# A change to a kernel

A Trainium2 kernel in raw Bass. Each change is traced through the code before it is run; then its result is given, and at the end why.

## The inputs

From the reference program:

~~~python
kernel_name = 'mk_macaron_d2_jaxref_r8_463be0'
~~~

The reference program's inputs, by name, type and shape:

~~~text
L0_attn_x: float32 [1, 1024, 512]
L0_attn_bv_q: float32 [4, 128]
L0_attn_bv_k: float32 [4, 128]
L0_attn_bv_v: float32 [4, 128]
L0_ffn_Wq: float32 [64, 512]
L0_ffn_Wr: float32 [48, 64]
L0_ffn_aux_keys: float32 [128, 64]
L0_ffn_aux_values: float32 [128, 512]
L0_ffn_Wvd: float32 [32, 512]
L0_ffn_Wvu: float32 [512, 32]
L0_ffn_Wu1: float32 [128, 512]
L0_ffn_bu1: float32 [128]
L0_ffn_Wu2: float32 [1, 128]
L0_ffn_bu2: float32 [1]
L0_ffn_gate_w1: float32 []
L0_ffn_gate_bias: float32 []
L0_ffn_log_rel: float32 [128]
L1_attn_wq: float32 [512, 512]
L1_attn_wk: float32 [512, 512]
L1_attn_wv: float32 [512, 512]
L1_attn_wo: float32 [512, 512]
L1_ffn_gate_w: float32 [8, 512]
L1_ffn_w1: float32 [8, 800, 512]
L1_ffn_w2: float32 [8, 512, 800]
L1_ffn_w3: float32 [8, 800, 512]
~~~

## The kernel

This version passes the check below. Parts that the changes do not touch are left out, as marked.

~~~python
from contextlib import ExitStack
import numpy as np
import concourse.bass as bass
from concourse import mybir
ALU = mybir.AluOpType
ACT = mybir.ActivationFunctionType
AX = mybir.AxisListType
F32 = mybir.dt.float32
BF16 = mybir.dt.bfloat16
U32 = mybir.dt.uint32
P = 128
T, D = 1024, 512
NT = T // P
C = D // P
HT_ = T // 2
BOT, RDIM, NSLOT, VB = 64, 48, 128, 32
NH0 = 4
NH1, HD1 = 32, 16
GH = 4
NG = NH1 // GH
SLOTS = 6
KS = SLOTS * HD1
VC = HD1 + 1
HP = HD1 // 2
QRING = 4
NE, FF, TOPK = 8, 800, 2
NBLK = (T * TOPK + NE * (P - 1)) // P
NPAIR = [NBLK - NBLK // 2, NBLK // 2]
FH = FF // 2
FC = FF // P
FR = FF - FC * P
EPS = 1e-5
NEG = -1.0e30
HOLE = -3.0e38
PSUM_F = 512
def macaron_program(nc, A, out, stages=6):
    ctx = ExitStack()
    with ctx:
        def sb(name, shape, dt=F32):
            return ctx.enter_context(nc.sbuf_tensor(name, shape, dt))
        def sem(name):
            return ctx.enter_context(nc.semaphore(name))
        X = sb("X", [P, NT, D])
        H = sb("H", [P, NT, D])
        HT = sb("HT", [P, C, T])
# ... lines 46 to 54 left out
        STAT = sb("STAT", [P, NT, 6])
        MV = sb("MV", [P, NT, 2])
        RS = sb("RS", [P, NT])
        VE = sb("VE", [P, NT])
        MH = sb("MH", [P, NT])
# ... lines 60 to 65 left out
        LR = sb("LR", [P, NSLOT])
        MK = sb("MK", [BOT, 2 * NSLOT])
        U = sb("U", [NSLOT, D])
        QKB = sb("QKB", [P, NH0])
        VBR = sb("VBR", [P, D])
        gateT = sb("gateT", [P, C, NE])
        ARENA_F = 36000
# ... lines 73 to 89 left out
        PS = ctx.enter_context(nc.psum_tensor("PS", [P, 8, PSUM_F], F32))
# ... lines 91 to 100 left out
        def S(name):
            if name not in sems:
                sems[name] = sem(name)
            return sems[name]
        counts = {"dve": 0, "act": 0, "pool": 0}
        def chain(eng, key, s):
            def link(ins):
                counts[key] += 1
                ins.then_inc(s, 1)
                eng.wait_ge(s, counts[key])
                return ins
            return link
        def end_stage(eng, k, engines=4):
            eng.drain().then_inc(stage_end, 1)
            eng.wait_ge(stage_end, engines * (k + 1))
        SL = ["ffn0", "attn0", "ffn0", "moe", "attn1", "moe"][:stages]
# ... lines 117 to 131 left out
        ROTD = take([2 * NT, P])
        ROTR = arena[0:1, ARENA_F - D - 2 * T:ARENA_F - D]
        ZERO = arena[:, ARENA_F - D:ARENA_F]
        take = carve()
        XH = take([NT, D])
        qT = take([T], parts=BOT)
        gT = take([T])
        SCR = take([NT, NSLOT])
        ATT = take([NT, NSLOT])
        REP = take([NT, NSLOT])
        EW = take([NT, NSLOT])
        EWT = take([NT, P])
        M8 = take([NT, 8])
        NMX = take([NT])
        SM = take([NT])
        VH, LV, NORM, SGL, UN, GT, GM, RSM = (take([NT]) for _ in range(8))
        ML = take([1])
        take = carve()
        HST = take([C, T])
# ... lines 151 to 156 left out
        XB = take([2, D])
        XBT = take([C, P])
        SG = take([2, FH])
        AC = take([FF])
        ACT_T = take([FC, P])
        ACT_R = take([P], parts=FR)
        YB = take([2, D])
        LGT = take([T], parts=NE)
        RT = sb("RT", [P, 1500])
        rt = [0]
        def rtake(shape, dt=F32, parts=P):
            n = int(np.prod(shape))
            ap = RT[0:parts, rt[0]:rt[0] + n]
            rt[0] += n
            assert rt[0] <= 1500
            if dt != F32:
                ap = ap.bitcast(dt)
            if len(shape) > 1:
                names = "abcdefg"[:len(shape)]
                ap = ap.rearrange(f"p ({' '.join(names)}) -> p {' '.join(names)}",
                                  **{k: v for k, v in zip(names, shape)})
            return ap
        LG = rtake([NT, NE])
        PR = rtake([NT, NE])
        LMX = rtake([NT])
        LSM = rtake([NT])
        V8 = rtake([NT, 8])
        I8 = rtake([NT, 8], U32)
        IF = rtake([NT, 2])
        WT = rtake([NT, 2])
        WS = rtake([NT])
        OH = rtake([NT, 2, NE])
        MM = rtake([NT, NE])
        OFF = rtake([NT + 1, NE])
        NB8 = rtake([NE, 8])
        BB = rtake([NE + 1])
        NBK = rtake([NE])
        POSE = rtake([NT, NE])
        POSK = rtake([NT, 2, NE])
        POSF = rtake([NT, 2])
        POS = rtake([NT, 2], U32)
        EBC = rtake([NBLK, NE], parts=1)
        EBF = rtake([NBLK], parts=1)
        EB = rtake([NBLK], U32, parts=1)
# ... lines 201 to 203 left out
        XG = nc.dram_tensor("xg_scratch", [NBLK * P, D], F32, kind="Internal").ap()
        YG = nc.dram_tensor("yg_scratch", [NBLK * P, D], F32, kind="Internal").ap()
        take = carve()
        QT = take([QRING, GH, T], BF16)
        KT = take([QRING, GH, T], BF16)
        WQKV = take([3, C, D])
        CS = take([2, T])
        VAW = NH1 * VC + (32 - VC)
        VA = take([NT, VAW])
        TR = take([2, HT_])
        RO = take([2, 2, HT_])
        PARTS = take([2, 6, HT_], BF16)
        MST = take([T], BF16)
        MP = take([2, GH, NT])
        NM = take([NT, GH])
        M3 = take([NT, GH, 3], BF16)
        REC = take([4 * GH])
        PB = WQKV.rearrange("p n c d -> p (n c d)").rearrange("p (a h t) -> p a h t", a=3, h=GH)
        WO = CS.rearrange("p n t -> p (n t)").rearrange("p (c d) -> p c d", c=C)
        OT = HT[:, 0, :].rearrange("p (a t) -> p a t", a=2)
        OTM = H
        OTT = HT
        CSD = nc.dram_tensor("cs_scratch", [1, 2 * T], F32, kind="Internal").ap()
        SPD = nc.dram_tensor("split_scratch", [2, 6, 2, P, T], BF16, kind="Internal").ap()
        block = ctx.enter_context(nc.Block())
        def cols(J, i):
            return max(J * HT_, i * P), (J + 1) * HT_
        STEPS0 = [(h, J, i) for h in range(NH0) for J in range(2) for i in range(4 * J + 4)]
        SMALL_LOADS = [
            (ident, "ident"), (identb, "identb"), (mask_ts, "mask_ts"), (mask_st, "mask_st"),
# ... lines 234 to 238 left out
        def sp_init(eng):
            for i in range(NT):
                eng.dma_start(X[:, i, :], A["x"][i * P:(i + 1) * P, :]).then_inc(s_xin, 16)
            for dst, name in SMALL_LOADS:
                eng.dma_start(dst if isinstance(dst, bass.AP) else dst[:], A[name]).then_inc(s_const, 16)
            eng.wait_ge(S("s_zero"), 1)
            for b in range(NBLK):
                eng.dma_start(XG[b * P:(b + 1) * P, :], ZERO).then_inc(S("s_fill"), 16)
            eng.wait_ge(S("s_rotr"), 1)
            eng.dma_start(CSD, ROTR).then_inc(S("s_csd"), 16)
        N_CONST = 16 * len(SMALL_LOADS)
        def dve_init(eng, link):
# ... lines 251 to 253 left out
            eng.wait_ge(s_const, N_CONST)
            link(eng.scalar_tensor_tensor(b_abs, binds, -1.0, binds, ALU.mult, ALU.max))
            link(eng.tensor_reduce(b_alpha, b_abs, AX.X, ALU.add))
            link(eng.tensor_scalar(b_alpha, b_alpha, 1.0 / P, None, ALU.mult))
            link(eng.tensor_scalar(b_abs, binds, 0.0, 2.0, ALU.is_ge, ALU.mult))
            link(eng.tensor_scalar(b_abs, b_abs, 1.0, None, ALU.subtract))
            for n in range(3):
                link(eng.scalar_tensor_tensor(b_hard[:, n, :], b_abs[:, n, :], b_alpha[:, n:n + 1], binds[:, n, :],
# ... lines 262 to 277 left out
        def pool_init(eng):
            eng.wait_ge(s_const, N_CONST)
            for n, rows in ((0, cosv), (1, sinv)):
                for i in range(NT):
                    ins = eng.tensor_scalar(ROTD[:, NT * n + i, :], ident[:], rows[:, i:i + 1], None, ALU.mult)
            ins.then_inc(S("s_rotd"), 1)
# ... lines 284 to 322 left out
        def pool_front(eng, link, k):
            if k == 0:
                link(eng.memset(MH[:], -0.5))
            for J in range(2):
                eng.wait_ge(s_moments, 2 * k + J + 1)
                link(eng.tensor_scalar(VE[:, 4 * J:4 * J + 4], MV[:, 4 * J:4 * J + 4, 1], EPS, None, ALU.add))
                eng.tensor_tensor(RS[:, 4 * J:4 * J + 4], VE[:, 4 * J:4 * J + 4], MH[:, 4 * J:4 * J + 4],
                                  ALU.pow).then_inc(s_rstd, 1)
        def pe_front(eng, k):
            for i in range(NT):
                eng.wait_ge(s_h, NT * k + i + 1)
                if i >= 2:
                    eng.wait_ge(s_ht, NT * k + i - 1)
                for c in range(C):
                    tr = eng.transpose(PS[:, i % 2, c * P:(c + 1) * P], H[:, i, c * P:(c + 1) * P], ident[:])
                tr.then_inc(s_tr, 1)
        def act_front(eng, k):
            for i in range(NT):
                eng.wait_ge(s_tr, NT * k + i + 1)
                eng.copy(HT[:, :, i * P:(i + 1) * P],
                         PS[:, i % 2, :].rearrange("p (c t) -> p c t", c=C)).then_inc(s_ht, 1)
# ... lines 344 to 392 left out
        def dve_ffn0(eng, link, k, f):
# ... lines 394 to 401 left out
            for J in range(2):
                eng.wait_ge(S("s_q"), 2 * f + J + 1)
                eng.tensor_copy(qT[:, J * HT_:(J + 1) * HT_], PS[0:BOT, 2 + 2 * J, :]).then_inc(S("s_qc"), 1)
            for i in range(NT):
                eng.wait_ge(S("s_sc"), NT * f + i + 1)
# ... lines 407 to 417 left out
            link(eng.tensor_tensor(ATT, ATT, REP, ALU.add))
            eng.tensor_reduce(NMX, ATT, AX.X, ALU.max, negate=True).then_inc(S("s_nmx"), 1)
            for i in range(NT):
                ins = eng.scalar_tensor_tensor(XH[:, i, :], H[:, i, :], 0.5, X[:, i, :], ALU.mult, ALU.add)
# ... lines 422 to 433 left out
            link(eng.tensor_scalar(UN, UN, 0.5, 1.0 / 1.5, ALU.subtract, ALU.mult))
            eng.tensor_scalar(UN, UN, 0.0, 1.0, ALU.max, ALU.min).then_inc(S("s_un"), 1)
            link(eng.reciprocal(RSM, SM))
            eng.wait_ge(S("s_gt"), f + 1)
# ... lines 438 to 475 left out
        def act_attn0(eng, link, k):
            for n, (h, J, i) in enumerate(STEPS0):
                a, b = cols(J, i)
                eng.wait_ge(S("s_s0"), n + 1)
                if n >= 4:
                    eng.wait_ge(S("s_av0"), n - 3)
                eng.activation(AT0[:, n % 4, 0:b - a], PS[:, 2 + n % 4, 0:b - a], ACT.Sigmoid,
                               scale=4.0 * P ** -0.5).then_inc(S("s_a0"), 1)
        def dve_attn0(eng, link, k):
            eng.wait_ge(s_ht, NT * k + NT)
            for h in range(NH0):
                eng.tensor_scalar(HST[:, h, :], HT[:, h, :], QKB[:, h:h + 1], None, ALU.mult).then_inc(S("s_hst"), 1)
            done = 0
            for h in range(NH0):
# ... lines 490 to 506 left out
        assert NBLK % 2 == 1
        def over_blocks(eng, body):
            for u in range(2):
                body(0, u, True, False)
            with eng.Fori(1, NB2 - 1) as n:
                for u in range(2):
                    body(n, u, False, False)
            body(NB2 - 1, 0, False, True)
        def sp_moe(eng, k, f):
            eng.wait_ge(S("s_eb"), f + 1)
            def weights(n, u, b):
                e = eng.value_load(EB[0:1, bass.ds(b, 1)], min_val=0, max_val=NE - 1)
                if not isinstance(n, int) or n >= 1:
                    eng.wait_ge(S("m_h"), 2 * (f * NBLK + b - 2) + 2)
                eng.dma_start(W13[:, u].rearrange("p m c f -> p (m c f)"),
                              A["w13"][bass.ds(e, 1)].rearrange("e p m c f -> p (e m c f)")).then_inc(w13_in[u], 16)
                if not isinstance(n, int) or n >= 1:
                    eng.wait_ge(S("m_y"), f * NBLK + b - 1)
                eng.dma_start(W2A[:, u].rearrange("p c d -> p (c d)"),
                              A["w2a"][bass.ds(e, 1)].rearrange("e p c d -> p (e c d)")).then_inc(w2_in[u], 16)
                eng.dma_start(W2B[:, u], A["w2b"][bass.ds(e, 1)].rearrange("e p d -> p (e d)")).then_inc(w2_in[u], 16)
            def rows_in(n, u, b):
                if not isinstance(n, int) or n >= 1:
                    eng.wait_ge(S("m_xtr"), f * NBLK + b - 1)
                eng.dma_start(XB[:, u], XG[bass.ds(b * P, P), :]).then_inc(xg_in[u], 16)
# ... lines 532 to 542 left out
        def pool_moe(eng, link, k, f):
# ... lines 544 to 546 left out
            for i in range(NT):
                for j in range(TOPK):
                    eng.indirect_dma_start(XG[:, :], bass.IndirectOffsetOnAxis(ap=POS[:, i, j:j + 1], axis=0),
                                           H[:, i, :], None).then_inc(S("s_scat"), 16)
            for u in range(2):
                eng.wait_ge(y_out[u], 16 * NPAIR[u] * (f + 1))
            for i in range(NT):
                for j, dst in ((0, YG0), (1, YG1)):
                    eng.indirect_dma_start(dst[:, i, :], None, YG[:, :],
                                           bass.IndirectOffsetOnAxis(ap=POS[:, i, j:j + 1], axis=0)).then_inc(yg_in[i], 16)
        yg_in = [sem(f"yg_in{i}") for i in range(NT)]
        def pe_moe(eng, k, f):
# ... lines 559 to 573 left out
            def turn_rows(n, u):
                eng.wait_ge(xg_in[u], 16 * (NPAIR[u] * f + n + 1))
                for c in range(C):
                    tr = eng.transpose(PS[:, 6, c * P:(c + 1) * P], XB[:, u, c * P:(c + 1) * P], ident[:])
                tr.then_inc(S("m_xtr"), 1)
            def hidden(B, u, hf, chunks, first):
                if chunks[0] == 0 and not first:
                    eng.wait_ge(S("m_act"), 2 * B + hf - 1)
                for c in chunks:
                    for m in range(2):
                        mm = eng.matmul(PS[:, 2 * hf + m, 0:FH], XBT[:, c, :], W13[:, u, m, c, hf * FH:(hf + 1) * FH],
                                        start=(c == 0), stop=(c == C - 1))
                if chunks[-1] == C - 1:
                    mm.then_inc(S("m_h"), 1)
            def body(n, u, first, last):
                B = f * NBLK + 2 * n + u
# ... lines 590 to 617 left out
        def act_moe(eng, link, k, f):
            eng.wait_ge(S("s_lmx"), f + 1)
            eng.activation(PR, LG, ACT.Exp).then_inc(S("s_pr"), 1)
            def rows_out(B):
                eng.wait_ge(S("m_xtr"), B + 1)
                eng.copy(XBT, PS[:, 6, :].rearrange("p (c t) -> p c t", c=C)).then_inc(S("m_xt"), 1)
            def body(n, u, first, last):
                B = f * NBLK + 2 * n + u
# ... lines 626 to 641 left out
        def dve_moe(eng, link, k, f):
            for J in range(2):
                eng.wait_ge(S("s_lgt"), 2 * f + J + 1)
                eng.tensor_copy(LGT[:, J * HT_:(J + 1) * HT_], PS[0:NE, 2 + J, :]).then_inc(S("s_lgtc"), 1)
            eng.wait_ge(S("s_lg"), f + 1)
            lg = PS[:, 4, 0:NT * NE].rearrange("p (a b) -> p a b", a=NT)
# ... lines 648 to 660 left out
            link(eng.tensor_tensor(WT, V8[:, :, 0:TOPK], WS.unsqueeze(2).broadcast_to([P, NT, TOPK]), ALU.mult))
            link(eng.tensor_scalar(WT, WT, 0.5, None, ALU.mult))
            link(eng.tensor_copy(IF, I8[:, :, 0:TOPK]))
            four = [P, NT, TOPK, NE]
# ... lines 665 to 676 left out
            for e in range(NE):
                link(eng.tensor_tensor(BB[:, e + 1:e + 2], BB[:, e:e + 1], NBK[:, e:e + 1], ALU.add))
            link(eng.tensor_scalar(NBK, BB[:, 0:NE], float(P), None, ALU.mult))
            link(eng.tensor_tensor(POSE, PS[:, 5, 0:NT * NE].rearrange("p (a b) -> p a b", a=NT), OFF[:, 0:NT, :], ALU.add))
            link(eng.tensor_tensor(POSE, POSE, NBK.unsqueeze(1).broadcast_to([P, NT, NE]), ALU.add))
# ... lines 682 to 686 left out
            link(eng.tensor_reduce(EBF, EBC, AX.X, ALU.add))
            link(eng.tensor_scalar(EBF, EBF, NE - 1.0, None, ALU.min))
            eng.tensor_copy(EB, EBF).then_inc(S("s_eb"), 1)
            def body(n, u, first, last):
                B = f * NBLK + 2 * n + u
                for hf in range(2):
                    eng.wait_ge(S("m_sg"), 2 * B + hf + 1)
                    eng.tensor_tensor(AC[:, hf * FH:(hf + 1) * FH], SG[:, hf, :], PS[:, 2 * hf + 1, 0:FH],
                                      ALU.mult).then_inc(S("m_act"), 1)
                    if hf == 0:
                        eng.wait_ge(S("m_t0"), B + 1)
                        eng.tensor_copy(ACT_T[:, 0:3, :],
                                        PS[:, 4, 0:3 * P].rearrange("p (c t) -> p c t", c=3)).then_inc(S("m_t0c"), 1)
            over_blocks(eng, body)
            for i in range(NT):
                eng.wait_ge(yg_in[i], 16 * TOPK * (f + 1))
                link(eng.scalar_tensor_tensor(X[:, i, :], YG0[:, i, :], WT[:, i, 0:1], X[:, i, :], ALU.mult, ALU.add))
                ins = eng.scalar_tensor_tensor(X[:, i, :], YG1[:, i, :], WT[:, i, 1:2], X[:, i, :], ALU.mult, ALU.add)
            link(ins)
        QSLOT = (0, 0, 1, 1, 0, 2)
        KSLOT = (0, 1, 0, 1, 2, 0)
        SCALE1 = HD1 ** -0.5
        WORK = [("qk", 1, 0, 0), ("qk", 1, 0, 1), ("qk", 0, 0, 0), ("qk", 0, 0, 1),
                ("v", 0), ("v", 1), ("v", 2), ("v", 3),
                ("v", 4), ("qk", 1, 1, 0), ("v", 5), ("qk", 1, 1, 1),
                ("v", 6), ("qk", 0, 1, 0), ("v", 7), ("qk", 0, 1, 1)]
        QK_AT = [w for w, it in enumerate(WORK) if it[0] == "qk"]
        STEPS1 = [(J, i) for J in range(2) for i in range(4 * J + 4)]
        def plan_attn1():
            def weave(a, b):
                cut = [len(b) * m // len(a) for m in range(len(a) + 1)]
                return [u for n, x in enumerate(a) for u in [x] + b[cut[n]:cut[n + 1]]]
            def project(w):
                return [("pm", w, j) for j in range(8 if WORK[w][0] == "qk" else 4)]
            def maxima(g):
                mine = [("max", g, h, i) for h in range(GH) for i in range(NT)]
                return mine + [("shift", g)]
            plan = []
            for w in range(4):
                plan += project(w) + [("rope", w)]
                if w >= 1:
                    plan += [("r1", w - 1), ("p3", w - 1), ("sw", w - 1)]
            plan += [("r1", 3), ("p3", 3), ("sw", 3)] + [("ld", g) for g in range(4)]
            for w in range(4, 8):
                plan += project(w) + [("vc", w - 4)]
            rest = []
            for w in range(8, 16):
                rest += project(w)
                if WORK[w][0] == "v":
                    rest.append(("vc", WORK[w][1]))
                    r = QK_AT.index(w - 1) if w > 8 else None
                    if r is not None:
                        rest.insert(-3, ("r1", r))
                        rest.insert(-1, ("p3", r))
                        rest.insert(-1, ("sw", r))
                else:
                    rest.append(("rope", QK_AT.index(w)))
            rest += [("r1", 7), ("p3", 7), ("sw", 7)]
            first = maxima(0) + maxima(1)
            first.insert(first.index(("shift", 0)) + 5, ("mtr", 0))
            plan += weave(rest, first) + [("mtr", 1)]
            for g in range(NG):
                exps = [("exp", g, J, i, h) for J, i in STEPS1 for h in range(GH)]
                body = []
                for n, u in enumerate(exps):
                    body.append(u)
                    if n % GH == GH - 1 and n >= GH:
                        J, i = STEPS1[n // GH - 1]
                        body.append(("av", g, J, i))
                        if (J, i) == (0, 3):
                            body.append(("oc", g, 0))
                    if n == 5 * GH + 2:
                        body.append(("turn", g, 0))
                    if n == GH + 2 and g >= 1:
                        body.append(("turn", g - 1, 1))
                    if n == 2 * GH and g >= 2 and g + 1 < NG:
                        body.append(("mtr", g + 1))
                plan += weave(body, maxima(g + 2)) if g + 2 < NG else body
                plan += [("av", g, 1, 7), ("oc", g, 1)]
                if g == 0:
                    plan.append(("mtr", 2))
                if g + 4 < NG:
                    plan.append(("ld", g + 4))
            return plan + [("turn", NG - 1, 1)]
        PLAN1 = plan_attn1()
        RING1 = [u for u in PLAN1 if u[0] in ("max", "mtr", "turn")]
        RING_AT = {u: m for m, u in enumerate(RING1)}
        def numbered():
            seen = {}
            for unit in PLAN1:
                n = seen.get(unit[0], 0)
                seen[unit[0]] = n + 1
                yield unit, n
        def ring(u):
            return 2 * (RING_AT[u] % 2)
        def done_before(w, kind):
            return sum(it[0] == kind for it in WORK[:w])
        def qk_of(w):
            return WORK[w][1:]
        def sp_attn1(eng, k):
            eng.wait_ge(stage_end, 4 * k)
            eng.wait_ge(S("s_csd"), 16)
            for n in (1, 0, 2):
                eng.dma_start(WQKV[:, n], A["wqkv"][:, n]).then_inc(S("s_wqkv"), 16)
                if n == 1:
                    eng.dma_start(CS.rearrange("p n t -> p (n t)"), CSD.broadcast_to([P, 2 * T])).then_inc(S("s_cs"), 16)
            for u, n in numbered():
                if u[0] == "sw":
                    r = u[1]
                    x, half, J = qk_of(QK_AT[r])
                    eng.wait_ge(S("s_p3"), r + 1)
                    eng.dma_start(SPD[x][:, half, :, J * HT_:(J + 1) * HT_].rearrange("a m t -> m a t"),
                                  PARTS[:, r % 2]).then_inc(S(f"s_pw{r % 2}"), 16)
                elif u[0] == "ld":
                    g = u[1]
                    half, at = g // 4, (g % 4) * GH * HP
                    for b in range(2):
                        eng.wait_ge(S(f"s_pw{b}"), 32 * (half + 1))
                    if g >= QRING:
                        eng.wait_ge(S("s_av"), 12 * (g - QRING + 1))
                    for x, dst, slots in ((1, KT, KSLOT), (0, QT, QSLOT)):
                        for s in range(SLOTS):
                            for par in range(2):
                                rows = SPD[x][2 * slots[s] + par, half, at:at + GH * HP, :]
                                lo = s * HD1 + par * HP
                                eng.dma_start(dst[lo:lo + HP, g % QRING], rows.rearrange("(h f) t -> f h t", h=GH)
                                              ).then_inc(S(f"s_ld{g % QRING}"), 16)
                    if g == QRING:
                        eng.wait_ge(S("s_rope"), len(QK_AT))
                        eng.dma_start(WO, A["wo"]).then_inc(S("s_wo"), 16)
                elif u[0] == "mtr":
                    g = u[1]
                    eng.wait_ge(S("s_md"), RING_AT[u] + 1)
                    if g >= QRING:
                        eng.wait_ge(S("s_av"), 12 * (g - QRING + 1))
                    for h in range(GH):
                        eng.dma_start(QT[KS:KS + 3, g % QRING, h, :], MST[3 * h:3 * h + 3, :]).then_inc(S("s_mr"), 16)
        def pool_attn1(eng, link, k):
            eng.memset(VA, 1.0).then_inc(S("s_va1"), 1)
            eng.wait_ge(S("s_va1"), 1)
            for r in range(len(QK_AT)):
                eng.wait_ge(S("s_rope"), r + 1)
                eng.tensor_tensor(RO[:, r % 2, 0, :], RO[:, r % 2, 0, :], TR[:, 0, :], ALU.subtract)
                eng.tensor_tensor(RO[:, r % 2, 1, :], RO[:, r % 2, 1, :], TR[:, 1, :], ALU.add).then_inc(S("s_radd"), 1)
            eng.wait_ge(S("s_radd"), len(QK_AT))
            eng.memset(KT[KS:KS + 3], 1.0).then_inc(S("s_kones"), 1)
        def pe_attn1(eng, k):
            eng.wait_ge(S("s_wqkv"), 48)
            eng.wait_ge(s_ht, NT * k + NT)
            for u, n in numbered():
                kind = u[0]
                if kind in ("max", "mtr", "turn") and RING_AT[u] >= 2:
                    eng.wait_ge(S("s_md"), RING_AT[u] - 1)
                if kind == "pm":
                    w, j = u[1:]
                    at = 4 + 2 * (w % 2)
                    if j == 0 and w >= 2:
                        eng.wait_ge(S("s_rope"), done_before(w - 1, "qk"))
                        if done_before(w - 1, "v"):
                            eng.wait_ge(S("s_vc"), done_before(w - 1, "v"))
                    if WORK[w][0] == "qk":
                        x, half, J = qk_of(w)
                        par, c = j // C, j % C
                        wcols = WQKV[:, x, c, half * 256:(half + 1) * 256].rearrange("p (m two) -> p m two", two=2)
                        mm = eng.matmul(PS[:, at + par, :], wcols[:, :, par], HT[:, c, J * HT_:(J + 1) * HT_],
                                        start=(c == 0), stop=(c == C - 1))
                        last = j == 2 * C - 1
                    else:
                        i = WORK[w][1]
                        mm = eng.matmul(PS[:, at, :], HT[:, j, i * P:(i + 1) * P], WQKV[:, 2, j, :],
                                        start=(j == 0), stop=(j == C - 1))
                        last = j == C - 1
                    if last:
                        mm.then_inc(S("s_proj"), 1)
                elif kind == "max":
                    g, h, i = u[1:]
                    slot, b, wide = g % QRING, ring(u), (i + 1) * P
                    if h == 0 and i == 0:
                        eng.wait_ge(S(f"s_ld{slot}"), 16 * 4 * SLOTS * (g // QRING + 1))
                    for lo in range(0, wide, HT_):
                        hi = min(lo + HT_, wide)
                        eng.matmul(PS[:, b + lo // HT_, 0:hi - lo], QT[0:KS, slot, h, i * P:(i + 1) * P],
                                   KT[0:KS, slot, h, lo:hi], start=True, stop=hi < wide, skip_group_check=True)
                    eng.matmul(PS[:, b + lo // HT_, hi - lo - P:hi - lo], identb[:], mask_ts[:], start=False, stop=True,
                               skip_group_check=True).then_inc(S("s_mf"), 1)
                elif kind == "mtr":
                    g = u[1]
                    eng.wait_ge(S("s_m3"), g + 1)
                    for i in range(NT):
                        tr = eng.transpose(PS[0:3 * GH, ring(u), :].bitcast(BF16)[:, i * P:(i + 1) * P],
                                           M3[:, i].rearrange("p h k -> p (h k)"), identb[:])
                    tr.then_inc(S("s_mf"), 1)
                elif kind == "exp":
                    g, J, i, h = u[1:]
                    slot = g % QRING
                    lo, hi = cols(J, i)
                    if n == 0:
                        eng.wait_ge(S("s_kones"), 1)
                        eng.wait_ge(S("s_rope"), len(QK_AT))
                        eng.wait_ge(S("s_vc"), NT)
                    if J == 0 and i == 0 and h == 0:
                        eng.wait_ge(S("s_mr"), 16 * GH * (g + 1))
                    if n >= 3:
                        eng.wait_ge(S("s_p"), n - 2)
                    bank = PS[:, 4 + n % 3, :]
                    diag = i >= 4 * J
                    mm = eng.matmul(bank[:, 0:hi - lo], KT[0:KS + 3, slot, h, i * P:(i + 1) * P],
                                    QT[0:KS + 3, slot, h, lo:hi], start=True, stop=not diag, skip_group_check=True)
                    if diag:
                        mm = eng.matmul(bank[:, 0:P], identb[:], mask_st[:], start=False, stop=True,
                                        skip_group_check=True)
                    mm.then_inc(S("s_st"), 1)
                elif kind == "av":
                    g, J, i = u[1:]
                    lo, hi = cols(J, i)
                    eng.wait_ge(S("s_p"), GH * (n + 1))
                    if i == 0 and 2 * g + J > 0:
                        eng.wait_ge(S("s_oc"), 2 * g + J)
                    for h in range(GH):
                        mm = eng.matmul(PS[32 * h:32 * h + 32, 7, lo - J * HT_:HT_],
                                        VA[:, i, (GH * g + h) * VC:(GH * g + h) * VC + 32],
                                        PB[:, n % 3, h, 0:hi - lo],
                                        start=(i == 0), stop=(i == 4 * J + 3), skip_group_check=True)
                    mm.then_inc(S("s_av"), 1)
                elif kind == "turn":
                    g, J = u[1:]
                    eng.wait_ge(S("s_oc"), 2 * g + J + 1)
                    for j in range(4):
                        tr = eng.transpose(PS[:, ring(u), j * P:(j + 1) * P], OT[:, J, j * P:(j + 1) * P], ident[:])
                    tr.then_inc(S("s_mf"), 1)
            eng.wait_ge(S("s_wo"), 16)
            eng.wait_ge(S("s_md"), len(RING1))
            for i in range(NT + 1):
                if i < NT:
# ... lines 921 to 934 left out
        def act_attn1(eng, link, k):
            for u, n in numbered():
                kind = u[0]
                if kind == "vc":
                    i = u[1]
                    w = WORK.index(("v", i))
                    if i == 0:
                        eng.wait_ge(S("s_va1"), 1)
                    eng.wait_ge(S("s_proj"), w + 1)
                    eng.copy(VA[:, i, 0:NH1 * VC].rearrange("p (h c) -> p h c", c=VC)[:, :, 0:HD1],
                             PS[:, 4 + 2 * (w % 2), :].rearrange("p (h d) -> p h d", d=HD1)).then_inc(S("s_vc"), 1)
                elif kind == "r1":
                    r = u[1]
                    eng.wait_ge(S("s_radd"), r + 1)
                    if r >= 2:
                        eng.wait_ge(S(f"s_pw{r % 2}"), 16 * (r // 2))
                    eng.copy(PARTS[:, r % 2, 0:2, :], RO[:, r % 2]).then_inc(S("s_p1"), 1)
                elif kind == "p3":
                    r = u[1]
                    eng.wait_ge(S("s_r1"), r + 1)
                    eng.copy(PARTS[:, r % 2, 2:4, :], RO[:, r % 2]).then_inc(S("s_p2"), 1)
                elif kind == "exp":
                    g, J, i, h = u[1:]
                    lo, hi = cols(J, i)
                    if n == 0:
                        eng.wait_ge(S("s_proj"), len(WORK))
                    eng.wait_ge(S("s_st"), n + 1)
                    if n >= 3 * GH:
                        eng.wait_ge(S("s_av"), n // GH - 2)
                    eng.activation(PB[:, (n // GH) % 3, h, 0:hi - lo], PS[:, 4 + n % 3, 0:hi - lo], ACT.Exp,
                                   scale=SCALE1).then_inc(S("s_p"), 1)
                elif kind == "oc":
                    g, J = u[1:]
                    eng.wait_ge(S("s_av"), 12 * g + (4 if J == 0 else 12))
                    if g >= 1:
                        eng.wait_ge(S("s_mf"), RING_AT[("turn", g - 1, J)] + 1)
                    eng.copy(OT[:, J, :], PS[:, 7, :]).then_inc(S("s_oc"), 1)
            for i in range(NT):
# ... lines 973 to 975 left out
        def dve_attn1(eng, link, k):
            eng.wait_ge(S("s_cs"), 16)
            for u, n in numbered():
                kind = u[0]
                if kind == "rope":
                    r = u[1]
                    w = QK_AT[r]
                    J = qk_of(w)[2]
                    t = slice(J * HT_, (J + 1) * HT_)
                    even, odd = PS[:, 4 + 2 * (w % 2), :], PS[:, 5 + 2 * (w % 2), :]
                    eng.wait_ge(S("s_proj"), w + 1)
# ... lines 987 to 990 left out
                    if r >= 1:
                        eng.wait_ge(S("s_radd"), r)
                    eng.tensor_tensor(TR[:, 0, :], odd, CS[:, 1, t], ALU.mult)
                    eng.tensor_tensor(TR[:, 1, :], even, CS[:, 1, t], ALU.mult).then_inc(S("s_rope"), 1)
                elif kind == "r1":
                    r = u[1]
                    eng.wait_ge(S("s_p1"), r + 1)
                    eng.tensor_tensor(RO[:, r % 2], RO[:, r % 2], PARTS[:, r % 2, 0:2, :],
                                      ALU.subtract).then_inc(S("s_r1"), 1)
                elif kind == "p3":
                    r = u[1]
                    eng.wait_ge(S("s_p2"), r + 1)
                    eng.tensor_tensor(PARTS[:, r % 2, 4:6, :], RO[:, r % 2], PARTS[:, r % 2, 2:4, :],
                                      ALU.subtract).then_inc(S("s_p3"), 1)
                elif kind == "max":
                    g, h, i = u[1:]
                    eng.wait_ge(S("s_mf"), RING_AT[u] + 1)
                    eng.tensor_reduce(MP[:, g % 2, h, i:i + 1], PS[:, ring(u):ring(u) + 2, :].rearrange(
                        "p a b -> p (a b)")[:, 0:(i + 1) * P], AX.X, ALU.max).then_inc(S("s_md"), 1)
                elif kind == "shift":
                    g = u[1]
                    eng.wait_ge(S("s_md"), RING_AT[("max", g, GH - 1, NT - 1)] + 1)
                    link(eng.tensor_scalar(NM, MP[:, g % 2].rearrange("p h a -> p a h"), -1.0, None, ALU.mult))
                    link(eng.tensor_copy(M3[:, :, :, 0], NM))
                    link(eng.tensor_tensor(NM, NM, M3[:, :, :, 0], ALU.subtract))
                    link(eng.tensor_copy(M3[:, :, :, 1], NM))
                    eng.tensor_tensor(M3[:, :, :, 2], NM, M3[:, :, :, 1], ALU.subtract).then_inc(S("s_m3"), 1)
                elif kind == "mtr":
                    g = u[1]
                    eng.wait_ge(S("s_mf"), RING_AT[u] + 1)
                    if g >= 1:
                        eng.wait_ge(S("s_mr"), 16 * GH * g)
                    eng.tensor_copy(MST[0:3 * GH, :], PS[0:3 * GH, ring(u), :].bitcast(BF16)).then_inc(S("s_md"), 1)
                elif kind == "turn":
                    g, J = u[1:]
                    eng.wait_ge(S("s_mf"), RING_AT[u] + 1)
                    o = PS[:, ring(u), :].rearrange("p (a h c) -> p a h c", a=4, h=GH)
                    rec = REC.rearrange("p (a h) -> p a h", a=4)
                    if 2 * g + J > 0:
                        eng.wait_ge(S("s_md"), RING_AT[("turn", g, 0) if J else ("turn", g - 1, 1)] + 1)
                    link(eng.reciprocal(rec, o[:, :, :, HD1]))
                    eng.tensor_tensor(OTM[:, 4 * J:4 * J + 4, g * GH * HD1:(g + 1) * GH * HD1].rearrange(
                        "p a (h d) -> p a h d", h=GH), o[:, :, :, 0:HD1],
                        rec.unsqueeze(3).broadcast_to([P, 4, GH, HD1]), ALU.mult).then_inc(S("s_md"), 1)
            for i in range(NT):
                eng.wait_ge(S("s_wop"), i + 1)
                eng.tensor_tensor(X[:, i, :], X[:, i, :], PS[:, 4 + i % 4, :], ALU.add).then_inc(S("s_x1"), 1)
            eng.wait_ge(S("s_x1"), NT)
        def instance(k):
            return SL[:k].count(SL[k])
        @block.sync
        def _(sp):
            sp_init(sp)
            for k, kind in enumerate(SL):
                if kind == "moe":
                    sp_moe(sp, k, instance(k))
                if kind == "attn1":
                    sp_attn1(sp, k)
            sp.wait_ge(stage_end, 4 * len(SL))
            for i in range(NT):
                sp.dma_start(out[i * P:(i + 1) * P, :], X[:, i, :]).then_inc(S("s_out"), 16)
            sp.wait_ge(S("s_out"), 16 * NT)
        @block.gpsimd
        def _(pool):
            link = chain(pool, "pool", c_pool)
            pool_init(pool)
            for k, kind in enumerate(SL):
                pool_front(pool, link, k)
                if kind == "moe":
                    pool_moe(pool, link, k, instance(k))
                if kind == "attn1":
                    pool_attn1(pool, link, k)
                end_stage(pool, k)
# ... lines 1064 to 1108 left out
def laid_out(x):
    f32 = np.float32
    c = np.ascontiguousarray
    bf = mybir.dt.np(BF16)
    def rows(w):
        return c(w.reshape(-1, P, w.shape[-1]).transpose(1, 0, 2))
    p, j = np.arange(P)[:, None], np.arange(P)[None, :]
# ... lines 1116 to 1147 left out
def build_program(nc, arrays, stages=6):
    aps = {n: nc.dram_tensor(f"in_{n}", a.shape, mybir.dt.from_np(a.dtype), kind="ExternalInput").ap()
           for n, a in arrays.items()}
    out = nc.dram_tensor("out_x", (T, D), F32, kind="ExternalOutput").ap()
    macaron_program(nc, aps, out, stages)
def kernel(**inputs):
    import concourse.bacc as bacc
    from concourse.bass_utils import run_bass_kernel_spmd
    nc = bacc.Bacc("TRN2", target_bir_lowering=False, num_devices=1)
    arrays = laid_out({n: np.asarray(a) for n, a in inputs.items()})
    build_program(nc, arrays)
    r = run_bass_kernel_spmd(nc, [{f"in_{n}": a for n, a in arrays.items()}], core_ids=[0])
    return np.asarray(r.results[0]["out_x"]).reshape(1, T, D)
~~~

## The check

Each version is built for the chip and then run in the instruction-level simulator with its race detector on. The run must end, and the outputs must be finite and agree with the reference within bounds. A version can fail by a data race, a semaphore race, a deadlock, NaN or inf, wrong values, a read of memory that it has not written, or a refusal by the build. The simulator fills memory that was never written with NaN and refuses most reads of bytes that still belong to an earlier tile.

## Change 1, to the kernel above

~~~diff
--- before.py
+++ after.py
@@ -224,7 +224,7 @@
         OTM = H
         OTT = HT
         CSD = nc.dram_tensor("cs_scratch", [1, 2 * T], F32, kind="Internal").ap()
-        SPD = nc.dram_tensor("split_scratch", [2, 6, 2, P, T], BF16, kind="Internal").ap()
+        SPD = nc.dram_tensor("split_scratch", [2, 2, 6, P, T], BF16, kind="Internal").ap()
         block = ctx.enter_context(nc.Block())
         def cols(J, i):
             return max(J * HT_, i * P), (J + 1) * HT_
@@ -707,70 +707,74 @@
         KSLOT = (0, 1, 0, 1, 2, 0)
         SCALE1 = HD1 ** -0.5
         WORK = [("qk", 1, 0, 0), ("qk", 1, 0, 1), ("qk", 0, 0, 0), ("qk", 0, 0, 1),
-                ("v", 0), ("v", 1), ("v", 2), ("v", 3),
-                ("v", 4), ("qk", 1, 1, 0), ("v", 5), ("qk", 1, 1, 1),
-                ("v", 6), ("qk", 0, 1, 0), ("v", 7), ("qk", 0, 1, 1)]
+                ("v", 0), ("v", 1), ("v", 2), ("v", 3), ("v", 4), ("v", 5), ("v", 6), ("v", 7),
+                ("qk", 1, 1, 0), ("qk", 1, 1, 1), ("qk", 0, 1, 0), ("qk", 0, 1, 1)]
         QK_AT = [w for w, it in enumerate(WORK) if it[0] == "qk"]
         STEPS1 = [(J, i) for J in range(2) for i in range(4 * J + 4)]
+        LEAD1 = 1.25
         def plan_attn1():
-            def weave(a, b):
-                cut = [len(b) * m // len(a) for m in range(len(a) + 1)]
-                return [u for n, x in enumerate(a) for u in [x] + b[cut[n]:cut[n + 1]]]
             def project(w):
                 return [("pm", w, j) for j in range(8 if WORK[w][0] == "qk" else 4)]
-            def maxima(g):
-                mine = [("max", g, h, i) for h in range(GH) for i in range(NT)]
-                return mine + [("shift", g)]
+            def split(r):
+                return [("r1", r), ("p3", r), ("sw", r)]
             plan = []
             for w in range(4):
-                plan += project(w) + [("rope", w)]
-                if w >= 1:
-                    plan += [("r1", w - 1), ("p3", w - 1), ("sw", w - 1)]
-            plan += [("r1", 3), ("p3", 3), ("sw", 3)] + [("ld", g) for g in range(4)]
-            for w in range(4, 8):
+                plan += project(w) + [("rope", w)] + (split(w - 1) if w >= 1 else [])
+            plan += split(3)
+            for w in range(4, 12):
                 plan += project(w) + [("vc", w - 4)]
-            rest = []
-            for w in range(8, 16):
-                rest += project(w)
-                if WORK[w][0] == "v":
-                    rest.append(("vc", WORK[w][1]))
-                    r = QK_AT.index(w - 1) if w > 8 else None
-                    if r is not None:
-                        rest.insert(-3, ("r1", r))
-                        rest.insert(-1, ("p3", r))
-                        rest.insert(-1, ("sw", r))
-                else:
-                    rest.append(("rope", QK_AT.index(w)))
-            rest += [("r1", 7), ("p3", 7), ("sw", 7)]
-            first = maxima(0) + maxima(1)
-            first.insert(first.index(("shift", 0)) + 5, ("mtr", 0))
-            plan += weave(rest, first) + [("mtr", 1)]
+                if 5 <= w < 9:
+                    plan.append(("ld", w - 5))
+            maxima = []
             for g in range(NG):
-                exps = [("exp", g, J, i, h) for J, i in STEPS1 for h in range(GH)]
-                body = []
-                for n, u in enumerate(exps):
-                    body.append(u)
-                    if n % GH == GH - 1 and n >= GH:
-                        J, i = STEPS1[n // GH - 1]
-                        body.append(("av", g, J, i))
-                        if (J, i) == (0, 3):
-                            body.append(("oc", g, 0))
-                    if n == 5 * GH + 2:
-                        body.append(("turn", g, 0))
-                    if n == GH + 2 and g >= 1:
-                        body.append(("turn", g - 1, 1))
-                    if n == 2 * GH and g >= 2 and g + 1 < NG:
-                        body.append(("mtr", g + 1))
-                plan += weave(body, maxima(g + 2)) if g + 2 < NG else body
-                plan += [("av", g, 1, 7), ("oc", g, 1)]
-                if g == 0:
-                    plan.append(("mtr", 2))
-                if g + 4 < NG:
-                    plan.append(("ld", g + 4))
-            return plan + [("turn", NG - 1, 1)]
+                at = 0.0
+                for h in range(GH):
+                    for i in range(NT):
+                        at += i + 2
+                        maxima.append((g - LEAD1 + at / (44.0 * GH), ("max", g, h, i)))
+                maxima.append((g + 1 - LEAD1, ("shift", g)))
+                maxima.append((g + 1 - LEAD1 + 0.08, ("mtr", g)))
+            others = []
+            for g in range(NG):
+                at = 0.0
+                for n, (J, i) in enumerate(STEPS1):
+                    lo, hi = cols(J, i)
+                    for h in range(GH):
+                        at += 1 + (hi - lo) / P
+                        others.append((g + at / (48.0 * GH), ("exp", g, J, i, h)))
+                    if n >= 1:
+                        others.append((g + at / (48.0 * GH), ("av", g) + STEPS1[n - 1]))
+                    if n == 4:
+                        others.append((g + at / (48.0 * GH), ("oc", g, 0)))
+                others.append((g + 1 + 2e-3, ("av", g, 1, 7)))
+                others.append((g + 1 + 2e-3, ("oc", g, 1)))
+                others.append((g + 0.5, ("turn", g, 0)))
+                others.append((g + 1.06, ("turn", g, 1)))
+                if g + QRING < NG:
+                    others.append((g + 1 + 2e-3, ("ld", g + QRING)))
+            for r in range(4, 8):
+                at = (r - 4) * LEAD1 / 4 - LEAD1
+                others += [(at + LEAD1 / 4 * j / 8, u) for j, u in enumerate(project(QK_AT[r]))]
+                others.append((at + LEAD1 / 4 * 0.99, ("rope", r)))
+                others += [(at + LEAD1 / 4 * (1.3 + 0.3 * j), u) for j, u in enumerate(split(r))]
+            both = sorted(maxima + others, key=lambda u: u[0])
+            return plan + [u for _, u in both]
         PLAN1 = plan_attn1()
         RING1 = [u for u in PLAN1 if u[0] in ("max", "mtr", "turn")]
         RING_AT = {u: m for m, u in enumerate(RING1)}
+        RING_BANK, RING_FREE = {}, {}
+        def lay_ring():
+            held, at = [0] * 4, 0
+            for m, u in enumerate(RING1):
+                n = 1 if u[0] == "max" and u[3] < 4 else 2
+                if n == 2 and at % 2:
+                    at += 1
+                banks = [(at + j) % 4 for j in range(n)]
+                RING_BANK[u], RING_FREE[u] = banks[0], max(held[b] for b in banks)
+                for b in banks:
+                    held[b] = m + 1
+                at += n
+        lay_ring()
         def numbered():
             seen = {}
             for unit in PLAN1:
@@ -778,11 +782,17 @@
                 seen[unit[0]] = n + 1
                 yield unit, n
         def ring(u):
-            return 2 * (RING_AT[u] % 2)
+            return RING_BANK[u]
         def done_before(w, kind):
             return sum(it[0] == kind for it in WORK[:w])
         def qk_of(w):
             return WORK[w][1:]
+        def restack(eng, x, g):
+            dst, slots = ((QT, QSLOT), (KT, KSLOT))[x]
+            for s in range(SLOTS):
+                rows = SPD[x][g // 4].rearrange("(a r) (f h) t -> a (r f) h t", r=2, f=HP)
+                eng.dma_start(dst[s * HD1:(s + 1) * HD1, g % QRING],
+                              rows[slots[s], :, (g % 4) * GH:(g % 4 + 1) * GH]).then_inc(S(f"s_ld{g % QRING}"), 16)
         def sp_attn1(eng, k):
             eng.wait_ge(stage_end, 4 * k)
             eng.wait_ge(S("s_csd"), 16)
@@ -795,22 +805,18 @@
                     r = u[1]
                     x, half, J = qk_of(QK_AT[r])
                     eng.wait_ge(S("s_p3"), r + 1)
-                    eng.dma_start(SPD[x][:, half, :, J * HT_:(J + 1) * HT_].rearrange("a m t -> m a t"),
+                    eng.dma_start(SPD[x][half, :, :, J * HT_:(J + 1) * HT_].rearrange("a m t -> m a t"),
                                   PARTS[:, r % 2]).then_inc(S(f"s_pw{r % 2}"), 16)
                 elif u[0] == "ld":
                     g = u[1]
-                    half, at = g // 4, (g % 4) * GH * HP
+                    half = g // 4
                     for b in range(2):
                         eng.wait_ge(S(f"s_pw{b}"), 32 * (half + 1))
                     if g >= QRING:
                         eng.wait_ge(S("s_av"), 12 * (g - QRING + 1))
-                    for x, dst, slots in ((1, KT, KSLOT), (0, QT, QSLOT)):
-                        for s in range(SLOTS):
-                            for par in range(2):
-                                rows = SPD[x][2 * slots[s] + par, half, at:at + GH * HP, :]
-                                lo = s * HD1 + par * HP
-                                eng.dma_start(dst[lo:lo + HP, g % QRING], rows.rearrange("(h f) t -> f h t", h=GH)
-                                              ).then_inc(S(f"s_ld{g % QRING}"), 16)
+                    restack(eng, 1, g)
+                    if g >= QRING:
+                        restack(eng, 0, g)
                     if g == QRING:
                         eng.wait_ge(S("s_rope"), len(QK_AT))
                         eng.dma_start(WO, A["wo"]).then_inc(S("s_wo"), 16)
@@ -824,19 +830,18 @@
         def pool_attn1(eng, link, k):
             eng.memset(VA, 1.0).then_inc(S("s_va1"), 1)
             eng.wait_ge(S("s_va1"), 1)
+            eng.memset(KT[KS:KS + 3], 1.0).then_inc(S("s_kones"), 1)
             for r in range(len(QK_AT)):
                 eng.wait_ge(S("s_rope"), r + 1)
                 eng.tensor_tensor(RO[:, r % 2, 0, :], RO[:, r % 2, 0, :], TR[:, 0, :], ALU.subtract)
                 eng.tensor_tensor(RO[:, r % 2, 1, :], RO[:, r % 2, 1, :], TR[:, 1, :], ALU.add).then_inc(S("s_radd"), 1)
-            eng.wait_ge(S("s_radd"), len(QK_AT))
-            eng.memset(KT[KS:KS + 3], 1.0).then_inc(S("s_kones"), 1)
         def pe_attn1(eng, k):
             eng.wait_ge(S("s_wqkv"), 48)
             eng.wait_ge(s_ht, NT * k + NT)
             for u, n in numbered():
                 kind = u[0]
-                if kind in ("max", "mtr", "turn") and RING_AT[u] >= 2:
-                    eng.wait_ge(S("s_md"), RING_AT[u] - 1)
+                if u in RING_AT and RING_FREE[u]:
+                    eng.wait_ge(S("s_md"), RING_FREE[u])
                 if kind == "pm":
                     w, j = u[1:]
                     at = 4 + 2 * (w % 2)
@@ -847,8 +852,9 @@
                     if WORK[w][0] == "qk":
                         x, half, J = qk_of(w)
                         par, c = j // C, j % C
-                        wcols = WQKV[:, x, c, half * 256:(half + 1) * 256].rearrange("p (m two) -> p m two", two=2)
-                        mm = eng.matmul(PS[:, at + par, :], wcols[:, :, par], HT[:, c, J * HT_:(J + 1) * HT_],
+                        wcols = WQKV[:, x, c, half * 256:(half + 1) * 256].rearrange(
+                            "p (h f two) -> p two f h", f=HP, two=2)
+                        mm = eng.matmul(PS[:, at + par, :], wcols[:, par], HT[:, c, J * HT_:(J + 1) * HT_],
                                         start=(c == 0), stop=(c == C - 1))
                         last = j == 2 * C - 1
                     else:
@@ -862,7 +868,7 @@
                     g, h, i = u[1:]
                     slot, b, wide = g % QRING, ring(u), (i + 1) * P
                     if h == 0 and i == 0:
-                        eng.wait_ge(S(f"s_ld{slot}"), 16 * 4 * SLOTS * (g // QRING + 1))
+                        eng.wait_ge(S(f"s_ld{slot}"), 16 * 2 * SLOTS * (g // QRING + 1))
                     for lo in range(0, wide, HT_):
                         hi = min(lo + HT_, wide)
                         eng.matmul(PS[:, b + lo // HT_, 0:hi - lo], QT[0:KS, slot, h, i * P:(i + 1) * P],
@@ -943,6 +949,10 @@
                     eng.wait_ge(S("s_proj"), w + 1)
                     eng.copy(VA[:, i, 0:NH1 * VC].rearrange("p (h c) -> p h c", c=VC)[:, :, 0:HD1],
                              PS[:, 4 + 2 * (w % 2), :].rearrange("p (h d) -> p h d", d=HD1)).then_inc(S("s_vc"), 1)
+                elif kind == "ld" and u[1] < QRING:
+                    for b in range(2):
+                        eng.wait_ge(S(f"s_pw{b}"), 32)
+                    restack(eng, 0, u[1])
                 elif kind == "r1":
                     r = u[1]
                     eng.wait_ge(S("s_radd"), r + 1)
@@ -1005,7 +1015,7 @@
                 elif kind == "max":
                     g, h, i = u[1:]
                     eng.wait_ge(S("s_mf"), RING_AT[u] + 1)
-                    eng.tensor_reduce(MP[:, g % 2, h, i:i + 1], PS[:, ring(u):ring(u) + 2, :].rearrange(
+                    eng.tensor_reduce(MP[:, g % 2, h, i:i + 1], PS[:, ring(u):ring(u) + i // 4 + 1, :].rearrange(
                         "p a b -> p (a b)")[:, 0:(i + 1) * P], AX.X, ALU.max).then_inc(S("s_md"), 1)
                 elif kind == "shift":
                     g = u[1]
~~~

### Trace

1. Hunks in order.
 - `SPD` goes from `[2, 6, 2, P, T]` to `[2, 2, 6, P, T]`: same size, axes now (x, half, part, m, t).
 - `WORK` is reordered: qk at 0-3, v at 4-11, qk at 12-15. The plan becomes a list sorted by float keys.
 - `lay_ring` gives each max/mtr/turn unit one or two of PSUM banks 0-3; `RING_FREE` holds the needed `s_md` count.
 - `restack` loads QT or KT with six 16-partition DMAs. SP does KT always and QT for g >= 4; ACT does QT for g < 4. The `s_ld` target is `16 * 2 * SLOTS`.
 - The KT ones memset moves to the start of the Pool code.
 - PE waits on `RING_FREE`. `wcols` becomes `p two f h`.
 - The DVE maximum reads `i // 4 + 1` banks.

2. Layout. The new columns are `m = f*16 + h`, where the old ones were `h*8 + f`. Does rope depend on m? `CS` is filled by `CSD.broadcast_to([P, 2 * T])` from a single row, so every partition holds the same cos/sin and the permutation does no harm. The write `SPD[x][half, :, :, ...].rearrange("a m t -> m a t")` is [128, 6, 512], matching `PARTS[:, r % 2]`.

3. The `restack` read. `SPD[x][g//4]` is [6, 128, 1024]. With `(a r) (f h) t`, r=2 and f=8, h is 16. The r step is 131072 and the f step 16384; 8 * 16384 = 131072, so `(r f)` merges into one step with count 16. `rows[slots[s], :, 4(g%4):4(g%4)+4]` is [16, 4, 1024], and the destination `[16 partitions, GH, T]` agrees. Row r*8+f is the old `lo = s*HD1 + par*HP` plus f, so Q and K keep their order. The destination takes its partitions from dim 0 alone, as the Trainium skill's SBUF page requires.

4. The stationary operand. `wcols[:, par]` is [128, 8, 16] with element steps 2 and 16: dim 0 is the partition, 128 columns in all, and the output has 128 partitions. The SBUF page gives operands step/count pairs in up to four dimensions, so the pattern can be encoded. Whether the builder demands a two-dimensional `lhsT` is not printed; that stays a small residual risk.

5. Plan order, front part. Units 0-3 run project, rope, then split of the previous one; then `split(3)`; then v units 4-11 with `ld 0..3` after w=5..8. PE at w=6 waits for `done_before(5, "v")` = 1 vc and 4 ropes, both earlier. At w=12 it waits for vc 7, at w=13 for vc 8, at w=14 for 5 ropes, at w=15 for 6. Rope 4 has key -1.25+0.309 = -0.941, before pm 14 at -0.625. Rope 5 at -0.628 precedes pm 15 at -0.3125. Ropes wait on `s_proj` w+1, with w from `QK_AT` = 0-3, 12-15.

6. Front to groups. Rope 7 has key about -0.003; the first exp has 5/192 = 0.026. `exp` n=0 on PE waits for 8 ropes and 8 vc, so banks 4-7 are free of projections. ACT waits `s_proj` 16 before writing PB, which overlays WQKV, and before any `oc` write into OT, which overlays HT. Split 7 falls at 0.094, 0.19 and 0.28, among the exps, and depends on Pool's eighth add, which follows rope 7.

7. RO and PARTS reuse. ACT r1 at r=4 waits `s_pw0 >= 32`, at r=6 48, at r=7 `s_pw1 >= 48`. Each next DMA on a parity starts only after the earlier ones on it, so no count mixes two DMAs in flight. Rope r comes after split(r-2) everywhere: p3 5 is at -0.4375, rope 7 at -0.003. Lines 987 to 990 are left out, so RO's own wait there is not judged.

8. Loads. Is 192 right? Six KT plus six QT DMAs at 16 each make 192 per group; the second use needs 384. Group 4's increments start only after `s_av >= 12`, and those av follow the maxima that waited for 192, so early increments cannot satisfy the first wait. ACT waits both `s_pw` at 32 before reading half 0, while later `sw` writes go to half 1. HWDGE from SP and ACT is allowed; the DMA page counts 16 per completed copy whichever queue issued it. QT's old bytes belong to an earlier stage that ACT left through `end_stage`.

9. Ring. PE and DVE both follow plan order, so `s_mf` and `s_md` count ring positions. First trips: max i=0..3 take banks 0,1,2,3 with no wait. i=4 takes 0,1 with free = max(1,2) = 2; i=5 takes 2,3 with free = 4; i=6 takes 0,1 with free = 5. If the cursor is odd before a pair, it skips a bank, so pairs start at 0 or 2. For i < 4 the matmul touches bank b only, and DVE's slice is `ring(u):ring(u)+1`; for i >= 4 both touch two. mtr writes 1024 bf16, one bank; turn writes four 128-column blocks, one bank. No PE write meets a DVE read of that bank. Each bank's first product has `start=True`, so its has_written bits are cleared before the mask is accumulated.

10. Maxima chain. The weights sum to 44 * 4 = 176, so the last max has key exactly g-0.25, equal to `shift`; the stable sort keeps max first. mtr is at g-0.17. Does M3 get overwritten early? Shift g+1 is at g+0.75, and DVE has by then passed mtr g, which waits for PE's transposes. MP of parity g is reused by max g+2 from g+0.75. MST waits `s_mr >= 64g`. exp g at g+0.026 waits for `64(g+1)` from SP's mtr g at g-0.17, so that wait is met by an earlier unit.

11. Exp, av, oc, turn. Exp weights sum to 48 * 4 = 192. The av of step n-1 shares its key with step n's last exp and follows it. av(g,0,3) and oc(g,0) are at g+0.396, before av(g,1,0), which needs that oc. av(g,1,7), oc(g,1) and ld(g+4) tie at g+1.002 in insertion order, before exp g+1. ld(g+4) waits `12(g+1)`, met by that av. turn(g,0) at 0.5 and turn(g,1) at 1.06 follow their oc. oc(g,1) needs turn(g-1,1) at g+0.06, long before. Last trip: turn(7,1) at 8.06 ends the plan, and every wait points backwards. No cycle.

12. The moved memset. `KT[KS:KS+3]` is partitions 96-98; restack writes 0-95, so they are disjoint. Pool is past `end_stage`, and PE still waits `s_kones` before reading row 96. It closes.

13. Left-out parts: the tail of `pe_attn1` and `act_attn1`, and the start of rope; the tail enters after `s_md` reaches `len(RING1)`. Weighing: no fault follows from the printed lines. The riskiest new access is the one-bank ring reuse, closed by `eng.wait_ge(S("s_md"), RING_FREE[u])` with the per-bank `held`. What remains is builder acceptance of the three-dimensional `lhsT`. The forecast is that it passes.

Verdict before the run: it passes the check (chance of passing: 83 in 100).

### Result

The version was refused by the build.

~~~text
AssertionError: matmul: the stationary operand (lhsT) lowers to [[36000, 128], [2, 8], [16, 16]], which must be a [K, M] pattern with exactly one free dimension (got 3 dims including the partition dim); slice or rearrange lhsT so its free dims merge (the compiler back end: "RHS AP can only have one free dimension")
  line 1162, in build_program: macaron_program(nc, aps, out, stages)
  line 1105, in macaron_program: @block.tensor
  line 1117, in _: pe_attn1(pe, k)
  line 857, in pe_attn1: mm = eng.matmul(PS[:, at + par, :], wcols[:, par], HT[:, c, J * HT_:(J + 1) * HT_],
~~~

## Trying a fix

The builder refuses the q/k projection's `lhsT`. Its lowered pattern has 128 partitions stepping 36000, then [2, 8] and [16, 16]: `f` steps 2 and `h` steps 16 over the weight's `(h f two)` columns. Eight steps of 2 do not equal one step of 16 in that order, so the two free dimensions cannot merge. The new `"p (h f two) -> p two f h"` line set it off; trace step 4 had left this as a risk. `restack` needs rows `m = f*16 + h`, since its `(r f)` merges only then. One repair is to supply those columns in one run. Restoring the old order alone would break `restack`. `H` has 4096 words per partition, exactly the q and k weights, and lies idle until the turns write `OTM`, so a permuted copy fits there. Other printed matmul weights have one free dimension.

~~~diff
--- before.py
+++ after.py
@@ -224,4 +224,8 @@
         OTM = H
         OTT = HT
+        WSRC = WQKV.rearrange("p n c d -> p (n c d)").rearrange(
+            "p (x n h f two) -> p x n two f h", x=3, n=2 * C, h=NH1 // 2, f=HP, two=2)
+        WPERM = H[:].rearrange("p i d -> p (i d)").rearrange(
+            "p (x n two m) -> p x n two m", x=2, n=2 * C, two=2, m=P)
         CSD = nc.dram_tensor("cs_scratch", [1, 2 * T], F32, kind="Internal").ap()
         SPD = nc.dram_tensor("split_scratch", [2, 2, 6, P, T], BF16, kind="Internal").ap()
@@ -838,4 +842,5 @@
         def pe_attn1(eng, k):
             eng.wait_ge(S("s_wqkv"), 48)
+            eng.wait_ge(S("s_wperm"), 4)
             eng.wait_ge(s_ht, NT * k + NT)
             for u, n in numbered():
@@ -853,7 +858,6 @@
                         x, half, J = qk_of(w)
                         par, c = j // C, j % C
-                        wcols = WQKV[:, x, c, half * 256:(half + 1) * 256].rearrange(
-                            "p (h f two) -> p two f h", f=HP, two=2)
-                        mm = eng.matmul(PS[:, at + par, :], wcols[:, par], HT[:, c, J * HT_:(J + 1) * HT_],
+                        mm = eng.matmul(PS[:, at + par, :], WPERM[:, x, 2 * c + half, par],
+                                        HT[:, c, J * HT_:(J + 1) * HT_],
                                         start=(c == 0), stop=(c == C - 1))
                         last = j == 2 * C - 1
@@ -985,4 +989,10 @@
                          PS[:, i % 2, :].rearrange("p (c t) -> p c t", c=C)).then_inc(S("s_ott"), 1)
         def dve_attn1(eng, link, k):
+            eng.wait_ge(S("s_wqkv"), 48)
+            eng.wait_ge(s_ht, NT * k + NT)
+            for x in (1, 0):
+                for par in range(2):
+                    eng.tensor_copy(WPERM[:, x, :, par].rearrange("p n (f h) -> p n f h", f=HP),
+                                    WSRC[:, x, :, par]).then_inc(S("s_wperm"), 1)
             eng.wait_ge(S("s_cs"), 16)
             for u, n in numbered():
~~~

Each `lhsT` becomes 128 adjacent columns. DVE waits for 48 on `s_wqkv` and for all `s_ht`, so the weights have landed and the transposes have left `H`; PE waits for all four copies. The turns overwrite `H` only after the projections, and `PB` still waits for `s_proj` 16. Arena space is unchanged; one semaphore is added. Risks are the four-dimensional copies, a reader of `H` in left-out lines, and later faults in the new plan that the refusal hid. Chance of passing: 77 in 100.

The patched version failed with a data race.

~~~text
RaceCondition: Serialization hazard (Pool instruction with Q7 core 0 writing SBUF partitions 96-111 then Pool instruction with Q7 core 6 writing SBUF partitions 96-111): the earlier instruction is Pool instruction #76 and engine Pool is only synchronized with Pool instructions through #75 when the current instruction issues; two Q7 cores both reading, or both writing, the same 16 SBUF partitions at the same time can corrupt data and hang the Pool engine (seen on trn2 hardware). Make the Pool engine wait for the earlier instruction's completion before it issues the current one.
Earlier instruction:
I-815 :  PL Memset wait:S[s_va1]>=1 out=[dt.bfloat16@arena_set+6928384:[[72000, 3], [1, 16384]]] mode=Const constant=16256  update:S[s_kones]++1
Current instruction:
[cut]
~~~

### A second try, on top of the first

The first try's fault is gone: the build accepts the weights, and a Pool race that the refusal hid now shows. `memset(KT[KS:KS + 3])` starts at partition 96, so Q7 core 0 writes there. The current instruction is cut, but in the code the next Pool instruction is the `tensor_tensor` on `RO`, which starts at partition 0, so core 6 owns 96-111. The message has Pool synchronized through #75 and the memset at #76; the intervening `s_rope` wait counts DVE's work and does not include the memset. The change moved the memset ahead of the `RO` loop; before, it came last, behind the `s_radd` wait. A repair can make Pool wait for `s_kones` before the loop. The early position stays, and the `VA` memset already has its own `s_va1` wait.

~~~diff
--- before.py
+++ after.py
@@ -836,4 +836,5 @@
             eng.wait_ge(S("s_va1"), 1)
             eng.memset(KT[KS:KS + 3], 1.0).then_inc(S("s_kones"), 1)
+            eng.wait_ge(S("s_kones"), 1)
             for r in range(len(QK_AT)):
                 eng.wait_ge(S("s_rope"), r + 1)
~~~

The memset itself raises `s_kones` to 1 on completion, so the added wait holds the first `RO` instruction until core 0 has left partitions 96-98. Nothing precedes the memset that depends on the loop, so no cycle arises, and PE's wait on the same count is unaffected. The remaining risk is a later race in the reordered ring, the two-queue loads or left-out lines, which this stop may have hidden. Chance of passing: 82 in 100.

The patched version passed the check.

The first repair was run without the second and got past the build; the second was run only on top of the first. The patched version was not run on a chip. Together the repairs cure both faults: Pool waits for the memset before the `RO` loop, and four weight copies come before the projections. The memset could also return behind `s_radd`. "Eight steps of 2 do not equal one step of 16" is false: they do, but f is outer, so the test is 16 * 16 against 2. That `H` lies idle rested partly on left-out lines.

## Why change 1 failed

The first fault is decided by the builder's rule that `lhsT` must lower to exactly one free dimension: two free dimensions merge only if the outer step equals the inner step times the inner count. Before the change, `wcols[:, :, par]` had one free dimension.

The second rule is that consecutive Pool instructions are no barrier between Q7 cores, as the Trainium skill's GPSIMD Engine Reference states. Before the change, the `s_radd` wait protected the memset.

On a chip. The build refuses this version, so no program exists and nothing reaches a chip.

The trace in hindsight. Step 4 went wrong. It derived the exact pattern, "[128, 8, 16] with element steps 2 and 16", then accepted it from a general limit of four dimensions for operands. The step named the right doubt, a two-dimensional `lhsT`, and filed it as "a small residual risk"; step 13 repeated that and still forecast a pass. The merge test was never done. The printed code pointed at the rule: `HT[:, j, i * P:(i + 1) * P]`, `XBT[:, c, :]`, `identb[:]` and the old `wcols[:, :, par]` each have one free dimension.

Step 12 went wrong too. It compared the moved memset's partitions with the rows that `restack` writes and with PE's read, and concluded "It closes". It did not compare the memset with the next Pool instruction. `KT` and `RO` hold different bytes, but the hazard goes by partitions and cores, and `s_kones` was then waited on by PE alone.

Step 2 is right that the permutation leaves the rope values alone, and step 3 that `restack` keeps Q and K in order. The patched version keeps that row order and makes the permutation in a copy of the weights.

To carry over. When a change reorders the columns of a matmul's stationary operand by a rearranged view, write out its steps and counts and check that the free dimensions merge into one. A general operand limit of four dimensions does not establish that `lhsT` may have two free ones. When a Pool instruction moves, compare its start partition and Q7 cores with those of the Pool instructions that no completion wait separates from it, even where the tensors are disjoint.
